# A change to a kernel

A Trainium2 kernel in raw Bass. Each change is traced through the code before it is run; then its result is given, and at the end why.

## The kernel

This version passes the check below. Parts that the changes do not touch are left out, as marked.

~~~python
from contextlib import ExitStack
import concourse.bass as bass
from concourse import mybir
ALU = mybir.AluOpType
ACT = mybir.ActivationFunctionType
F32 = mybir.dt.float32
BF16 = mybir.dt.bfloat16
I32 = mybir.dt.int32
U32 = mybir.dt.uint32
U16 = mybir.dt.uint16
AX = mybir.AxisListType
P = 128
GC = 7
TURN = 4
L = 16
# ... lines 16 to 22 stand in the diff
SLOPE = 0.2
LN_EPS = 1e-6
RES_EPS = 1e-5
MASKED = -1e38
WHOLE = 12582912.0
LOWEST = -1e37
def sizes(n_nodes, n_edges):
    used = -(-n_edges // P)
    blocks = -(-n_nodes // P)
    passes = max(-(-used // TILES), 2)
    tiles = (passes + 2) * TILES
    chunks = -(-used // SA)
    bucket_groups = -(-((used + blocks) // GC + blocks + 1) // TURN) * TURN
    return dict(used=used, tiles=tiles, blocks=blocks, gp=-(-used // P), passes=passes, most_passes=max(chunks * blocks, passes) + 2,
                chunks=chunks, rec_tiles=bucket_groups * GC, sum_tiles=used + SA)
def build(nc, a, n_nodes, n_edges):
    z = sizes(n_nodes, n_edges)
    NT, NB, GP, RT, EP, NPM, NCH = (z[n] for n in ("tiles", "blocks", "gp", "rec_tiles", "passes", "most_passes", "chunks"))
    USED, NTA = z["used"], z["sum_tiles"]
    NH = NB + 1
    D = a["x"].shape[1]
    DE0 = a["edge64"].shape[2]
    W0 = D + DE0
    KC = D // P
    HW = D + 2
    NS = NT // L
    NGC = RT // GC
# ... lines 50 to 52 left out
    FAR = 4096.0
    DST = 1 << (NB * P - 1).bit_length()
    NBP = NB + NB % 2
    N2 = 2 * NBP
    assert N2 <= P
    nodetab = nc.dram_tensor("nodetab", [NH * P, HW], F32, kind="Internal").ap()
    x1_rows = nc.dram_tensor("x1_rows", [NH * P, D], F32, kind="Internal").ap()
    recs = nc.dram_tensor("recs", [2 * SPAN, 1], F32, kind="Internal").ap()
    with ExitStack() as top:
        def sb(name, shape, dt=F32, ctx=top):
            return ctx.enter_context(nc.sbuf_tensor(name, shape, dt))
        def sem(name, ctx=top):
            return ctx.enter_context(nc.semaphore(name))
        def clear_after(ctx):
            taken = nc.snapshot_sems()
            def clear():
                nc.clear_and_free_semaphores(nc.allocated_since(taken))
                nc.all_engine_barrier()
            ctx.callback(clear)
        def stage_sem(name):
            return nc.alloc_semaphore(name=name)
        pairs = [top.enter_context(nc.psum_tensor(f"bank{i}", [P, 1024], F32)) for i in range(4)]
        banks = [pairs[i // 2][:, i % 2 * 512:(i % 2 + 1) * 512] for i in range(8)]
        opened = sem("opened")
        def wait_alone(eng, *waits):
            waits = [(on, eng.to_reg(count)) for on, count in waits]
            eng.wait_ge(opened, 1)
            for on, count in waits:
                eng.wait_ge(on, count)
        def in_pairs(t):
            return t.rearrange("p t (c w) -> p t c w", w=2)
        def pairs_over(row, many):
            pairs = row.rearrange("p (c w) -> p c w", w=2)
            return pairs.unsqueeze(1).to_broadcast([P, many, row.shape[1] // 2, 2])
        def over_pairs(two, wide):
            return two.unsqueeze(2).to_broadcast([P, two.shape[1], wide // 2, 2])
        iota = sb("iota", [P, P])
        lane = sb("lane", [P, 1])
        ident = sb("ident", [P, P])
        ones = sb("ones", [P, P])
        c_turns = sb("c_turns", [P, 2], I32)
        c_block = sb("c_block", [P, NGC], I32)
        at_all = sb("at_all", [P, NS + U], I32)
        at_rel = sb("at_rel", [P, NS])
        left = sb("left", [P, NS])
        dump = sb("dump", [P, 1])
        q_start = sb("q_start", [P, NS], I32)
        q_end = sb("q_end", [P, NS], I32)
        redo = sb("redo", [P, 1], I32)
        passes = sb("passes", [P, 1], I32)
        below_bf = sb("below_bf", [P, P], BF16)
        ident_bf = sb("ident_bf", [P, P], BF16)
        ones_bf = sb("ones_bf", [P, P], BF16)
        iota_one = sb("iota_one", [P, P])
        one_up = sb("one_up", [P, P], BF16)
        iota_b = sb("iota_b", [P, NBP], BF16)
        p_all = sb("p_all", [P, NH])
        mid = top.enter_context(ExitStack())
# ... lines 111 to 120 left out
        with ExitStack() as ctx:
# ... lines 122 to 187 left out
            PACK = 512 // NB
# ... lines 189 to 191 left out
            def _(sp):
                sp.dma_start(dst_g[:], a["dst_groups"]).then_inc(idx_in, 16)
                sp.dma_start(dst_i[:], a["dst"]).then_inc(idx_in, 16)
                sp.dma_start(hi_i[:], a["src"]).then_inc(idx_in, 16)
                sp.dma_start(src_i[:], a["src"][:, 0:NTA]).then_inc(idx_in, 16)
                sp.wait_ge(blank_ready, 1)
                for n in range(2):
                    sp.dma_start(recs[n * SPAN:(n + 1) * SPAN, :].rearrange("(p t) w -> p (t w)", p=P), blank[:]).then_inc(blanked, 16)
                sp.wait_ge(blanked, 2 * 16)
# ... lines 201 to 210 left out
            def _(pe):
# ... lines 212 to 217 left out
                for g in range(NS):
                    pe.wait_ge(here_ready, g + 1)
                    bank, at = banks[g // PACK % 2], g % PACK * NB
                    if g % PACK == 0 and g >= 2 * PACK:
                        pe.wait_ge(kept, g // PACK - 1)
                    for t in range(L):
                        ins = nc.tensor.matmul(bank[:, at:at + NB], ones_bf[:], here[g % 2][:, t, 0:NB], start=(t == 0), stop=(t == L - 1))
# ... lines 225 to 388 left out
        with ExitStack() as ctx:
# ... lines 390 to 398 left out
            rows = sb("rows", [P, SA, W0], F32, ctx)
            row["a_edge"], row["ew_b"] = rows[:, 0, 0:D], rows[:, 1, 0:D]
            hot = [sb(f"hot{u}", [P, max(SUMS), P], F32, ctx) for u in range(HR)]
            picked = [sb(f"picked{j}", [P, max(SUMS)], I32, ctx) for j in range(NB_SUMS)]
# ... lines 403 to 429 left out
            s_cur = sb("s_cur", [P, W0], F32, ctx)
# ... lines 431 to 449 left out
            x_in = [sem(f"x_in{j}", ctx) for j in range(NB_SUMS)]
            e_in = [sem(f"e_in{j}", ctx) for j in range(NB_SUMS)]
            o = {n: sem(n, ctx) for n in (
                "y_ready", "logit_ready", "hb_ready", "tri_ready", "tri_kept", "paired", "looked", "halved", "ranked",
                "slot_ready", "tagged_ready", "sorted", "rows_ready", "at_ready", "summed", "hot_ready",
# ... lines 455 to 468 left out
            SORT, TURNED, S_PS = banks[4][:, 0:3 * N2], banks[4][0:N2, 3 * N2:3 * N2 + P], banks[5][:, 0:W0]
            assert 3 * N2 + P <= 512
            Y0, LOG0, SUM0 = 2 * EB, max(n - kk for kk, n in enumerate(SINCE)), NB_SUMS
            STARTS = [sum(SUMS[:j]) for j in range(NB_SUMS)]
            BATCH = [j for j, n in enumerate(SUMS) for _ in range(n)]
            FIRST, LAST = 3, 30
            SUM_AT = [FIRST + s * (LAST - FIRST + 1) // SA for s in range(SA)]
            def count_of(eng):
                return eng.value_load(passes[0:1, 0:1], min_val=EP, max_val=NPM - 1)
            def block_at(eng, p):
                return eng.value_load(block_i[:, bass.ds(p, 1)], min_val=0, max_val=NB)
            def tile_at(eng, p):
                return eng.value_load(tile_i[:, bass.ds(p, 1)], min_val=0, max_val=USED)
            def edges_at(eng, p):
                return eng.value_load(edges_i[:, bass.ds(p, 1)], min_val=0, max_val=EP + 1)
            @block.sync
            def _(sp):
                def load(dst, src):
                    sp.dma_start(dst, src).then_inc(w_in, 16)
                load(w_edge[:, 0:D], a["ew_W"])
                for n, name in enumerate(("a_tgt", "a_nbr", "a_edge")):
                    load(row[name], a["a_W"][n:n + 1, :].to_broadcast([P, D]))
                for name in ("w_b", "ew_b", "aggr_scale", "aggr_bias", "out_scale", "out_bias"):
                    load(row[name], a[name].to_broadcast([P, D]))
                load(ab_col[:], a["a_b"].to_broadcast([P, 1]))
                for c in range(KC):
                    load(w_msg[:, c, :], a["W_message"][c * P:(c + 1) * P, :])
                    load(w_node[:, c, :], a["w_W"][c * P:(c + 1) * P, :])
                    for n in range(3):
                        load(w_mlp[:, n, c, :], a[f"mlp_W{n}"][c * P:(c + 1) * P, :])
                load(w_msg[0:DE0, KC, :], a["W_message"][D:D + DE0, :])
                for n in range(3):
                    load(b_mlp[:, n, :], a[f"mlp_b{n}"])
                def load_x(p):
                    sp.wait_ge(nx["x1"], p)
                    d = block_at(sp, p)
                    sp.dma_start(x_blk[:], a["x"][bass.ds(d * P, P), :]).then_inc(nx["x"], 16)
                n = count_of(sp)
                with sp.Fori(0, n) as p:
                    e = edges_at(sp, p)
                    t0 = tile_at(sp, p)
                    for c in range(TILES // EB):
# ... lines 511 to 519 stand in the diff
                wait_alone(sp, (nx["tab_out"], n * 16 + 16))
            W_LOADS = 1 + 3 + 6 + 1 + KC * 5 + 1 + 3
            @block.gpsimd
            def _(pool):
                p_ = nc.gpsimd
                def write(p, u):
                    wait_alone(pool, (o["rows_ready"], p * U + (u + 1)), (o["at_ready"], p * U + (u + 1)), (rows_out, p * (U * 16) + u * 16))
                    pool.indirect_dma_start(out=recs, out_offset=bass.IndirectOffsetOnAxis(ap=at_now[u][0:N2, :].bitcast(U32), axis=0),
                                            in_=out_rows[u][0:N2, :], in_offset=None).then_inc(rows_out, 16)
                def gathers(p, *batches):
                    for j in batches:
                        wait_alone(pool, (o["picked_ready"], p * NB_SUMS + (j + 1)), (o["summed"], p * NB_SUMS + (j + 1)))
                        for s in range(SUMS[j]):
                            pool.indirect_dma_start(
                                out=rows[:, STARTS[j] + s, 0:D], out_offset=None, in_=a["x"],
                                in_offset=bass.IndirectOffsetOnAxis(ap=picked[j][:, s:s + 1].bitcast(U32), axis=0),
                            ).then_inc(x_in[j], 16)
                for u in range(U):
                    p_.memset(out_rows[u][:], 0.0).then_inc(o["rows_ready"], 1)
                n = count_of(pool)
# ... lines 540 to 548 stand in the diff
                pool.wait_ge(rows_out, n * (U * 16) + 2 * U * 16)
            @block.tensor
            def _(pe):
                pe.wait_ge(w_in, W_LOADS * 16)
                pe.wait_ge(consts, 1)
                mm = nc.tensor.matmul
                def edge(p, kk):
                    c = kk // EB
                    if kk % EB == 0:
                        pe.wait_ge(f_in[c % 2], p * (TILES // EB // 2 * 16) + (c // 2 + 1) * 16)
                    if kk % 2 == 0:
                        pe.wait_ge(o["seeded"], p * TILES + (kk + 2))
                    y = logits_of(kk)
                    f0 = kk % (2 * EB)
                    mm(y, feats[:, f0 * P:(f0 + 1) * P], w_edge[:], start=False, stop=True, skip_group_check=True
                       ).then_inc(o["y_ready"], 1)
                def add_rows(p, kk):
                    for s in range(SA):
                        if SUM_AT[s] != kk:
                            continue
                        j = BATCH[s]
                        if s == 0:
                            pe.wait_ge(nx["s"], p + 1)
                        if s == STARTS[j]:
                            size = SUMS[j] * 16
                            pe.wait_ge(x_in[j], p * size + size)
                            pe.wait_ge(e_in[j], p * 16 + 16)
                            pe.wait_ge(o["hot_ready"], p * NB_SUMS + (j + 1))
                        ins = mm(S_PS, hot[j % HR][:, s - STARTS[j], :], rows[:, s, :], start=(s == 0), stop=(s == SA - 1),
                                 skip_group_check=True)
                        if s == STARTS[j] + SUMS[j] - 1:
                            ins.then_inc(o["summed"], 1)
# ... lines 581 to 586 left out
                def sort(w, u, tiles, last=False):
# ... lines 588 to 594 left out
                    for t in tiles:
                        at = u * L + t
                        ins = mm(SORT, slot[:, at, :], tagged[:, at, :, :, :].rearrange("p n f b -> p (n f b)"), start=(t == 0),
# ... lines 598 to 605 left out
                def turn_s(d):
# ... lines 607 to 609 left out
                    nc.tensor.transpose(TR[0:DE0, KC * P:(KC + 1) * P], s_cur[:, D:W0], ident[:]).then_inc(nx["sps"], 1)
# ... lines 611 to 633 left out
                    pe.wait_ge(nx["res2"], d + 1)
                    turn(ND, lambda c: h_t[:, c, :], "back")
                def turn_x1(d):
                    pe.wait_ge(nx["x1"], d + 1)
                    turn(YT, lambda c: x1_cur[:, c * P:(c + 1) * P], "x1ps")
                def hidden(d):
                    pe.wait_ge(nx["x1t"], d + 1)
                    for c in range(KC):
                        ins = mm(ND[:, 0:D], x1_t[:, c, :], w_node[:, c, :], start=(c == 0), stop=(c == KC - 1))
                    ins.then_inc(nx["hid"], 1)
                node = {3: turn_s, 5: messages, 10: turn_h0, 12: layer(0, "h0t"), 15: layer(1, "res0"), 18: layer(2, "res1"), 21: back,
                        28: turn_x1, 30: hidden}
                def body(p):
                    for kk in range(TILES):
                        edge(p, kk)
                        add_rows(p, kk)
                        for u, first in enumerate((4, 12)):
                            if first <= kk < first + 4:
                                sort(p, u, tuple(range((kk - first) * 4, (kk - first) * 4 + 4)))
                        if kk == 9:
                            triangle(p)
                        if kk in (9, 17):
                            turn_rows(p, (9, 17).index(kk))
                        if kk in node:
                            node[kk](p)
                for bank in LOGITS:
                    ins = mm(bank[:, 0:D + 2], ones[:], w_edge[:], start=True, stop=True)
                ins.then_inc(o["primed"], 1)
                n = count_of(pe)
                with pe.Fori(0, n) as p:
                    body(p)
                steps = [node[kk] for kk in sorted(node)]
                steps[0](n)
                steps[1](n)
                sort(n, 0, tuple(range(L)), last=True)
                steps[2](n)
                turn_rows(n, 0)
                steps[3](n)
                sort(n, 1, tuple(range(L)), last=True)
                steps[4](n)
                turn_rows(n, 1)
                for step in steps[5:]:
                    step(n)
            @block.scalar
            def _(act):
                act.wait_ge(w_in, W_LOADS * 16)
                act.wait_ge(consts, 1)
                s = nc.scalar
                AHEAD = 3
                def seed(p, kk):
                    act.wait_ge(o["logit_ready"], p * TILES + (kk - SINCE[kk % TILES] + 1 + LOG0))
                    s.copy(logits_of(kk), b_edge[:]).then_inc(o["seeded"], 1)
                def keep_triangle(p):
                    act.wait_ge(o["tri_ready"], p + 1)
                    act.wait_ge(o["turned"], p * U + 1)
                    s.copy(starts[:].rearrange("p u b -> p (u b)"), TRI).then_inc(o["tri_kept"], 1)
                def place(w, u, e):
                    act.wait_ge(rows_out, w * (U * 16) + (u + 1) * 16)
                    s.copy(at_now[u][:], at_all[:, bass.ds(e * U + u, 1)]).then_inc(o["at_ready"], 1)
                def key_pairs(p, e):
                    act.wait_ge(o["tagged_ready"], p + 1)
                    s.copy(key_two[:], key[:, :, bass.ds(e * TILES, TILES)].unsqueeze(3).to_broadcast([P, 3, TILES, 2])
                           ).then_inc(o["keys_ready"], 1)
                def pick(p, j, tile):
                    if not isinstance(p, int):
                        act.wait_ge(o["summed"], p * NB_SUMS + (j + 1))
                    s.copy(picked[j][:, 0:SUMS[j]], src_i[:, bass.ds(tile + STARTS[j], SUMS[j])]).then_inc(o["picked_ready"], 1)
                SUM_KK = [SUM_AT[at] for at in STARTS]
                pick_at = {(SUM_KK[j + 1] + 2 if j + 1 < NB_SUMS else TILES - 1): j for j in range(NB_SUMS)}
# ... lines 703 to 715 left out
                    s.copy(h_t[:].rearrange("p c n -> p (c n)"), YT).then_inc(nx["h0t"], 1)
                def lift_h0(d):
                    act.wait_ge(nx["h0t"], d + 1)
                    for m in range(KC):
                        ins = s.activation(lifted[:, m, :], h_t[:, m, :], ACT.Identity, bias=b_mlp[:, 0, m:m + 1])
                    ins.then_inc(nx["lift0"], 1)
                def lift_h1(d):
                    act.wait_ge(nx["res0"], d + 1)
                    for m in range(KC):
                        ins = s.activation(lifted[:, m, :], h_t[:, m, :], ACT.Identity, bias=b_mlp[:, 1, m:m + 1])
                    ins.then_inc(nx["lift1"], 1)
                def take_x1(d):
                    act.wait_ge(nx["x1ps"], d + 1)
                    s.copy(x1_t[:].rearrange("p c n -> p (c n)"), YT).then_inc(nx["x1t"], 1)
                    at = block_at(act, d)
                    act.dma_start(x1_rows[bass.ds(at * P, P), :], x1_cur[:]).then_inc(nx["x1_out"], 16)
                def take_p(d):
                    at = block_at(act, d)
                    act.wait_ge(nx["tab"], d + 1)
                    act.dma_start(nodetab[bass.ds(at * P, P), :], tab[:]).then_inc(nx["tab_out"], 16)
                    s.activation(p_all[:, bass.ds(at, 1)], p_cur[:], ACT.Identity, bias=ab_col[:, 0:1]).then_inc(nx["p"], 1)
                def deviation(*norms):
                    def fn(d):
                        for n in norms:
                            act.wait_ge(nx["var"], d * 3 + n + 1)
                            s.activation(std[:], mv[:, 1:2], ACT.Sqrt, bias=eps[n][:, 0:1]).then_inc(nx["std"], 1)
                    return fn
                node = {4: take_s, 7: deviation(0), 11: take_h0, 12: lift_h0, 15: lift_h1, 23: deviation(1), 25: deviation(2),
                        29: take_x1, 31: take_p}
                def body(p, e, tile):
                    for kk in range(TILES):
                        seed(p, kk + AHEAD)
                        if kk in (9, 13):
                            place(p, (9, 13).index(kk), e)
                        if kk == 6:
                            key_pairs(p, e)
                        if kk in pick_at:
                            pick(p + 1, pick_at[kk], tile)
                        if kk in (8, 16):
                            pack(p, (8, 16).index(kk))
                        if kk in (10, 18):
                            keep_rows(p, (10, 18).index(kk))
                        if kk == 10:
                            keep_triangle(p)
                        if kk in node:
                            node[kk](p)
                s.activation(std[:], eps[0][:], ACT.Sqrt, bias=eps[0][:, 0:1]).then_inc(nx["root"], 1)
                act.wait_ge(nx["root"], 1)
                act.wait_ge(o["primed"], 1)
                for kk in range(AHEAD):
                    seed(0, kk)
                for u in range(U):
                    s.copy(at_now[u][:], dump[:]).then_inc(o["at_ready"], 1)
                tile = tile_at(act, 0)
                for j in range(NB_SUMS):
                    pick(0, j, tile)
                n = count_of(act)
                with act.Fori(0, n) as p:
                    e = edges_at(act, p)
                    tile = tile_at(act, p + 1)
                    body(p, e, tile)
                e = edges_at(act, n)
                for u in range(U):
                    place(n, u, e)
                steps = [node[kk] for kk in sorted(node)]
                steps[0](n)
                steps[1](n)
                pack(n, 0)
                steps[2](n)
                keep_rows(n, 0)
                steps[3](n)
                pack(n, 1)
                steps[4](n)
                keep_rows(n, 1)
                for step in steps[5:]:
                    step(n)
                wait_alone(act, (nx["p"], n + 1), (nx["x1_out"], n * 16 + 16))
            @block.vector
            def _(dve):
                v = nc.vector
                done = [0]
                def link(ins):
                    done[0] += 1
                    ins.then_inc(dve_done, 1)
                    dve.wait_ge(dve_done, done[0])
                flat = "p t n -> p (t n)"
                junk = hot[0][:].rearrange(flat)[:, 0:D]
                link(v.memset(tab[:], 1.0))
                for n, e in enumerate((LN_EPS, LN_EPS, RES_EPS)):
                    link(v.memset(eps[n][:], e))
                link(v.tensor_tensor(not_after[:], iota[:, 0:L].unsqueeze(1).to_broadcast([P, L, L]),
# ... lines 807 to 828 left out
                def find(p, at):
                    wait_alone(dve, (o["tagged_ready"], p + 1))
                    v.tensor_tensor(in_pairs(hb[:]), pairs_over(iota_b[:], TILES), over_pairs(hi_two[:, bass.ds(at, TILES), :], NBP),
# ... lines 832 to 842 left out
                def in_lane(p, u, at):
                    pairs = hi_two[:, bass.ds(at + u * L, L), :]
                    v.tensor_tensor(in_pairs(parts[:, u * L:(u + 1) * L, NBP:NBP + L]), pairs_over(hi_f[:, bass.ds(at + u * L, L)], L),
# ... lines 846 to 883 left out
                def split_logits(w, at):
                    wait_alone(dve, (o["logit_ready"], w * TILES + LOG0))
                    v.tensor_tensor(r_rest[:], r_cur[:], r_cur[:].bitcast(BF16)[:, 1::2], ALU.subtract).then_inc(o["parts_ready"], 1)
                    v.tensor_copy(r_all[:, bass.ds(at, TILES)], r_cur[:])
                    v.tensor_copy(r_two[:, 0, :, :], upper(r_cur))
                    wait_alone(dve, (o["parts_ready"], w * 2 + 1))
                    v.tensor_copy(r_two[:, 1, :, :], upper(r_rest))
                    v.tensor_tensor(r_two[:, 2, :, :], r_rest[:].unsqueeze(2).to_broadcast([P, TILES, 2]), upper(r_rest), ALU.subtract
                                    ).then_inc(o["parts_ready"], 1)
                    wait_alone(dve, (o["parts_ready"], w * 2 + 2))
# ... lines 894 to 901 left out
                def base_of(p):
                    v.tensor_copy(base_cur[:], base_go[:, bass.ds(p, 1), 0]).then_inc(o["base_ready"], 1)
                def local(p, tile):
                    wait_alone(dve, (o["base_ready"], p + 1))
                    v.tensor_scalar(rel[:], dst_f[:, bass.ds(tile, SA)], base_cur[:, 0:1], None, ALU.subtract
                                    ).then_inc(o["rel_ready"], 1)
                    wait_alone(dve, (o["rel_ready"], p + 1))
                def go_on(p):
                    v.tensor_copy(go[:], base_go[:, bass.ds(p, 1), 1]).then_inc(o["go_ready"], 1)
                def one_hot(p, j):
                    if not isinstance(p, int):
                        dve.wait_ge(o["summed"], p * NB_SUMS + (j - HR + 1 + SUM0))
                    shape = [P, SUMS[j], P]
                    at = STARTS[j]
                    v.tensor_tensor(hot[j % HR][:, 0:SUMS[j], :], iota[:].unsqueeze(1).to_broadcast(shape),
                                    rel[:, at:at + SUMS[j]].unsqueeze(2).to_broadcast(shape), ALU.is_equal).then_inc(o["hot_ready"], 1)
                def take_sums(p):
                    dve.wait_ge(o["summed"], p * NB_SUMS + (NB_SUMS + SUM0))
# ... lines 920 to 957 left out
                def out_sum(d):
                    dve.wait_ge(nx["back"], d + 1)
                    step(d, v.tensor_tensor(u2[:], ND[:, 0:D], x_blk[:], ALU.add))
                    measure(d)
                def out_norm(d):
                    scaled(d, 1)
                    step(d, v.scalar_tensor_tensor(u2[:], u2[:], mv[:, 0:1], row["out_scale"], ALU.subtract, ALU.mult))
                    step(d, v.scalar_tensor_tensor(u2[:], u2[:], rstd[:, 0:1], row["out_bias"], ALU.mult, ALU.add))
                    step(d, v.tensor_tensor(u2[:], u2[:], x_blk[:], ALU.add))
                    measure(d)
                def last_norm(d):
                    scaled(d, 2)
                    dve.wait_ge(nx["p"], d)
                    v.tensor_scalar(x1_cur[:], u2[:], mv[:, 0:1], rstd[:, 0:1], ALU.subtract, ALU.mult).then_inc(nx["x1"], 1)
                def table(d):
                    dve.wait_ge(nx["hid"], d + 1)
                    dve.wait_ge(nx["tab_out"], d * 16)
                    step(d, v.tensor_tensor(u2[:], ND[:, 0:D], row["w_b"], ALU.add))
                    step(d, v.scalar_tensor_tensor(tab[:, 0:D], u2[:], SLOPE, u2[:], ALU.mult, ALU.max))
                    step(d, v.tensor_tensor_reduce(u2[:], tab[:, 0:D], row["a_nbr"], 1.0, 0.0, ALU.mult, ALU.add,
                                                   tab[:, D:D + 1]))
                    step(d, v.tensor_tensor_reduce(u2[:], tab[:, 0:D], row["a_tgt"], 1.0, 0.0, ALU.mult, ALU.add,
                                                   p_cur[:]))
                    v.memset(stats[:], 0.0).then_inc(nx["tab"], 1)
                    assert count[0] == NDV, count[0]
                node = {5: add_x, 7: first_norm, 12: residual(0), 15: residual(1), 18: residual(2), 21: out_sum, 23: out_norm, 25: last_norm,
                        30: table}
                SUM_KK = [SUM_AT[s] for s in STARTS]
                hot_at = {SUM_KK[j - 2] + 1: j for j in range(2, NB_SUMS)}
                def body(p, e, tile):
                    at = e * TILES
                    split_logits(p, at)
                    for kk in range(TILES):
                        edge(p, kk)
                        if kk < 3:
                            tag_logits(p, kk)
                        if kk == 3:
                            find(p, at)
                        if 4 <= kk < 7:
                            totals(p, kk - 4)
                        if kk in (7, 8):
                            in_lane(p, kk - 7, at)
                        if kk in (9, 10):
                            up_to_here(p, kk - 9)
                        if kk in (12, 13):
                            look_up(p, kk - 12)
                        if kk == 14:
                            halve(p)
                        if kk == 15:
                            halve_again(p)
                        if kk == 16:
                            rank_of(p)
                        if kk == 17:
                            rank_pairs(p)
                        if kk in (18, 21, 26, 28):
                            slots(p, (18, 21, 26, 28).index(kk))
                        if kk in (17, 20, 25):
                            tag_keys(p, (17, 20, 25).index(kk))
                        if kk in hot_at:
                            one_hot(p, hot_at[kk])
                        if kk in node:
                            node[kk](p)
                        if kk == 22:
                            base_of(p + 1)
                            go_on(p)
                        if kk == 23:
                            local(p + 1, tile)
                        if kk == 24:
                            one_hot(p + 1, 0)
                        if kk == 27:
                            one_hot(p + 1, 1)
                        if kk == 30:
                            take_sums(p)
                dve.sem_inc(o["y_ready"], Y0)
                dve.sem_inc(o["logit_ready"], LOG0)
                dve.sem_inc(o["summed"], SUM0)
                dve.sem_inc(o["slot_ready"], 4)
                dve.sem_inc(nx["s"], 1)
                tile = tile_at(dve, 0)
                base_of(0)
                local(0, tile)
                one_hot(0, 0)
                one_hot(0, 1)
                n = count_of(dve)
                with dve.Fori(0, n) as p:
                    e = edges_at(dve, p)
                    tile = tile_at(dve, p + 1)
                    count[0] = 0
                    body(p, e, tile)
                e = edges_at(dve, n)
                split_logits(n, e * TILES)
                for m in range(3):
                    tag_logits(n, m)
                count[0] = 0
                for kk in sorted(node):
                    node[kk](n)
        early.close()
        with ExitStack() as ctx:
            clear_after(ctx)
            hb = sb("hb_again", [P, L, NB], BF16, ctx)
            hf = sb("hf_again", [P, NB, L + 1], F32, ctx)
            keep = sb("keep_again", [P, NB, L + 1], BF16, ctx)
            upto = sb("upto_again", [P, NB, L + 1], F32, ctx)
            mine = sb("mine_again", [P, L, NB], F32, ctx)
            rank = sb("rank_again", [P, L], F32, ctx)
            slot = sb("slot_again", [P, L, P], F32, ctx)
            tagged = sb("tagged_again", [P, L, 2, NBP], F32, ctx)
            key_now = sb("key_now", [P, L], F32, ctx)
            out_rows = sb("rows_again", [P, P], F32, ctx)
            rel = sb("rel_again", [P, 1], F32, ctx)
            rem = sb("rem", [P, 1], F32, ctx)
            any_left = sb("any_left", [P, 1], F32, ctx)
            at_f = sb("at_f", [P, 1], F32, ctx)
            at_now = sb("at_again", [P, 1], I32, ctx)
            found = stage_sem("found")
            tri_ready = stage_sem("tri_again")
            step_done = stage_sem("step_again")
            slot_ready = stage_sem("slot_again_ready")
            sorted_ready = stage_sem("sorted_again_ready")
            rows_ready = stage_sem("rows_again_ready")
# ... lines 1078 to 1082 left out
            def redone(eng, group, again):
                n = eng.value_load(redo[0:1, 0:1], min_val=1, max_val=NS)
                with eng.Fori(0, n) as g:
                    lo = eng.value_load(q_start[0:1, bass.ds(g, 1)], min_val=0, max_val=NS * (L + 1))
                    hi = eng.value_load(q_end[0:1, bass.ds(g, 1)], min_val=1, max_val=NS * (L + 1))
                    group(g)
                    with eng.Fori(lo, hi) as q:
                        again(q)
            @block.vector
            def _(dve):
# ... lines 1093 to 1097 left out
                def group(g):
# ... lines 1099 to 1104 left out
                    tiles = bass.ds(g * L, L)
# ... lines 1106 to 1118 left out
                    step(v.tensor_tensor(tagged[:, :, 1, 0:NB], hb[:], r_all[:, bass.ds(g * L + TILES, L)].unsqueeze(2).to_broadcast(cells),
                                         ALU.mult))
                    assert count[0] == NG_STEPS
                def q_now(g):
                    return dve.value_load(q_start[0:1, bass.ds(g, 1)], min_val=0, max_val=NS * (L + 1))
# ... lines 1124 to 1158 left out
            def _(pool):
                p = nc.gpsimd
                def group(g):
                    lo = pool.value_load(q_start[0:1, bass.ds(g, 1)], min_val=0, max_val=NS * (L + 1))
                    p.tensor_copy(rel[:], at_rel[:, bass.ds(g, 1)]).then_inc(place_step, 1)
                    p.tensor_copy(rem[:], left[:, bass.ds(g, 1)]).then_inc(place_step, 1)
# ... lines 1165 to 1182 left out
                with pool.Fori(0, n) as g:
                    lo = pool.value_load(q_start[0:1, bass.ds(g, 1)], min_val=0, max_val=NS * (L + 1))
                    hi = pool.value_load(q_end[0:1, bass.ds(g, 1)], min_val=1, max_val=NS * (L + 1))
                    group(g)
                    with pool.Fori(lo, hi) as q:
# ... lines 1188 to 1191 left out
        with ExitStack() as ctx:
# ... lines 1193 to 1221 left out
            summed = sems("weighted")
# ... lines 1223 to 1236 left out
            def wait_group(eng, sems, i, u, n=0, step=(1, 1)):
                i, u = back(i, u, n)
                eng.wait_ge(sems[u], i * step[0] + step[1])
            def turns(eng, step):
                n = eng.value_load(c_turns[0:1, 0:1], min_val=2, max_val=NGC // TURN)
                last = eng.value_load(c_turns[0:1, 1:2], min_val=1, max_val=NGC // TURN)
                for u in range(TURN):
                    step(0, u, first=min(u, 2), ends=0)
                with eng.Fori(1, n) as i:
# ... lines 1246 to 1249 left out
            def block_of(eng, i, u):
                at = i.with_bounds(min_val=0, max_val=NGC // TURN - 1) if not isinstance(i, int) else i
                return eng.value_load(c_block[0:1, bass.ds(at * TURN + u, 1)], min_val=0, max_val=NB)
            def tile0(i, u):
                at = i.with_bounds(min_val=0, max_val=NGC // TURN - 1) if not isinstance(i, int) else i
                return at * (TURN * GC) + u * GC
            @block.sync
            def _(sp):
                for n in range(2):
                    sp.dma_start(staged[:, n, :, :], recs[n * SPAN:(n + 1) * SPAN, :].rearrange("(c p w) o -> p c (w o)", p=P, w=P)
                                 ).then_inc(recs_in, 16)
                sp.dma_start(x1_all[:], x1_rows[0:NB * P, :].rearrange("(b p) w -> p b w", p=P)).then_inc(x1_in, 16)
                sp.wait_ge(decoded, 4)
                n = sp.value_load(c_turns[0:1, 0:1], min_val=2, max_val=NGC // TURN)
                with sp.Fori(0, n) as i:
                    for u in range(TURN):
                        sp.wait_ge(nbr_in[u], i * (GC * 16))
                        sp.dma_start(nbr_idx[u][:], nbr_all[:, bass.ds(tile0(i, u), GC)]).then_inc(idx_in[u], 16)
                sp.wait_ge(x1_in, 16)
            @block.gpsimd
            def _(pool):
                n = pool.value_load(c_turns[0:1, 0:1], min_val=2, max_val=NGC // TURN)
                with pool.Fori(0, n) as i:
                    for u in range(TURN):
                        for k in range(GC):
                            wait_alone(pool, (idx_in[u], i * 16 + 16), (summed[u], i))
# ... lines 1276 to 1280 left out
            def _(pe):
# ... lines 1282 to 1292 left out
                def weigh(i, u, first):
# ... lines 1294 to 1299 left out
                    ins.then_inc(summed[u], 1)
# ... lines 1301 to 1318 left out
            def _(act):
                s = nc.scalar
                def place_logits(i, u):
                    wait_group(act, logit_ready, i, u)
                    act.wait_ge(summed[u], i)
# ... lines 1324 to 1327 left out
                def decays(i, u):
                    wait_group(act, max_steps, i, u, step=NEW)
                    here = m_all[:, bass.ds(block_of(act, i, u), 1)]
# ... lines 1331 to 1345 left out
            def _(dve):
# ... lines 1347 to 1361 left out
                def mask(i, u):
                    dve.wait_ge(x_ready[u], i)
                    for k in range(GC):
                        v.tensor_scalar(off[:, u * GC + k, :], iota_bf[:], lane_f[:, bass.ds(tile0(i, u) + k, 1)], MASKED,
                                        ALU.not_equal, ALU.mult)
                def logits(i, u):
                    dve.wait_ge(nbr_in[u], (i + 1) * (GC * 16))
                    v.tensor_tensor(logit[u][:], r_at[:, bass.ds(tile0(i, u), GC)],
                                    nbr[:, u * GC:(u + 1) * GC, D], ALU.add).then_inc(logit_ready[u], 1)
                def maximum(i, u, first):
# ... lines 1372 to 1374 left out
                    p_here = p_all[:, bass.ds(d, 1)]
# ... lines 1376 to 1378 left out
                    v.scalar_tensor_tensor(m_new[u][:], best[u][:], p_here, m_all[:, bass.ds(d, 1)], ALU.add,
# ... lines 1380 to 1389 left out
                def add(i, u, first):
                    here = o_all[:, bass.ds(block_of(dve, i, u), 1), :].squeeze(1)
                    wait_group(dve, summed, i, u)
# ... lines 1393 to 1409 left out
        with ExitStack() as ctx:
# ... lines 1411 to 1420 left out
            summed = sem("summed_f", ctx)
# ... lines 1422 to 1430 left out
            SPANS = [(b, min(b + 7, NB)) for b in range(0, NB, 7)]
# ... lines 1432 to 1434 left out
            def _(sp):
                for c, (b0, b1) in enumerate(SPANS):
                    sp.wait_ge(res_ready, c + 1)
                    full = min(b1, NB - 1)
                    if full > b0:
                        sp.dma_start(a["out"][b0 * P:full * P, :].rearrange("(b p) w -> p b w", p=P), rows_of(b0, full)
                                     ).then_inc(out_done, 16)
                    if b1 == NB:
                        sp.dma_start(a["out"][(NB - 1) * P:n_nodes, :], o_all[0:LAST, NB - 1, 0:D]).then_inc(out_done, 16)
                sp.wait_ge(out_done, (len(SPANS) + (1 if SPANS[-1][1] - SPANS[-1][0] > 1 else 0)) * 16)
            @block.gpsimd
            def _(pool):
                for c, (b0, b1) in enumerate(SPANS):
                    pool.wait_ge(bent, c + 1)
                    nc.gpsimd.tensor_tensor(rows_of(b0, b1), rows_of(b0, b1), x1_all[:, b0:b1, :], ALU.add).then_inc(summed, 1)
# ... lines 1450 to 1476 left out
            def _(dve):
                v = nc.vector
                def bend(c):
                    rows = rows_of(*SPANS[c])
                    dve.wait_ge(scaled, c + 1)
                    v.scalar_tensor_tensor(rows, rows, SLOPE, rows, ALU.mult, ALU.max).then_inc(bent, 1)
                def measure(c):
                    b0, b1 = SPANS[c]
                    dve.wait_ge(summed, c + 1)
# ... lines 1486 to 1510 left out
def layout(f):
# ... lines 1512 to 1521 left out
    ins = dict(
# ... lines 1523 to 1526 left out
        edge64=np.ascontiguousarray(e64.reshape(z["sum_tiles"], P, -1).transpose(1, 0, 2)),
# ... lines 1528 to 1555 left out
~~~

## The check

Each version is built for the chip and then run in the instruction-level simulator with its race detector on. The run must end, and the outputs must be finite and agree with the reference within bounds. A version can fail by a data race, a semaphore race, a deadlock, NaN or inf, wrong values, a read of memory that it has not written, or a refusal by the build. The simulator fills memory that was never written with NaN and refuses most reads of bytes that still belong to an earlier tile.

## Change 1, to the kernel above

~~~diff
--- before.py
+++ after.py
@@ -16,7 +16,7 @@
 U = 2
 TILES = L * U
 EB = 4
-SUMS = (5, 5, 5, 4, 4, 4, 4, 4)
+SUMS = (7, 7, 7, 7, 7)
 HR = 4
 SA = sum(SUMS)
 NB_SUMS = len(SUMS)
@@ -511,9 +511,10 @@
                         sp.wait_ge(o["y_ready"], p * TILES + (c * EB - EB + Y0))
                         sp.dma_start(feats[:, c % 2 * EB * P:(c % 2 + 1) * EB * P],
                                      a["edge128"][:, bass.ds(e * (TILES * P) + c * EB * P, EB * P)]).then_inc(f_in[c % 2], 16)
-                        j, at = c, STARTS[c]
-                        sp.wait_ge(o["summed"], p * NB_SUMS + (j + 1))
-                        sp.dma_start(rows[:, at:at + SUMS[j], D:W0], a["edge64"][:, bass.ds(t0 + at, SUMS[j]), :]).then_inc(e_in[j], 16)
+                        if c < NB_SUMS:
+                            j, at = c, STARTS[c]
+                            sp.wait_ge(o["summed"], p * NB_SUMS + (j + 1))
+                            sp.dma_start(rows[:, at:at + SUMS[j], D:W0], a["edge64"][:, bass.ds(t0 + at, SUMS[j]), :]).then_inc(e_in[j], 16)
                         if c == 0:
                             load_x(p)
                 load_x(n)
@@ -540,9 +541,9 @@
                 with pool.Fori(0, n) as p:
                     gathers(p, 0)
                     write(p, 0)
-                    gathers(p, 1, 2)
+                    gathers(p, 1)
                     write(p, 1)
-                    gathers(p, 3, 4, 5, 6, 7)
+                    gathers(p, 2, 3, 4)
                 for m in range(2):
                     for u in range(U):
                         write(n + m, u)
~~~

### Trace

1. The diff, hunk by hunk.
 - Hunk 1 sets `SUMS = (7, 7, 7, 7, 7)`. It alters `NB_SUMS` (8 to 5), `max(SUMS)` (5 to 7), `STARTS`, `BATCH`, `SUM0`, the shapes of `hot` and `picked`, the number of `x_in` and `e_in` semaphores, and all counts over `summed`, `hot_ready` and `picked_ready`.
 - Hunk 2 guards the `edge64` load in the sync loop with `c < NB_SUMS`; it touches `rows[..., D:W0]` and `e_in[j]`.
 - Hunk 3 regroups `gathers` on gpsimd around `write(p, 1)`; it touches `rows[..., 0:D]`, `picked` and `x_in`.

2. Derived sizes. `SA` was 5+5+5+4·5 = 35 and is now 5·7 = 35, so `rows`, `rel`, `NTA`, `chunks` and `SUM_AT` are unchanged. `STARTS` = 0, 7, 14, 21, 28. With `SUM_AT[s] = 3 + s*28//35`, `SUM_KK` = 3, 8, 14, 19, 25. The batches end at s = 6, 13, 20, 27, 34, at kk 7, 13, 19, 24, 30.

3. Space. Each `hot` goes from 5·128·4 = 2560 to 3584 bytes per partition, 4096 more over four buffers; `picked` shrinks a little. The allocations beside them are in left-out lines, so no total can be formed. No refusal follows from printed lines.

4. Does the sync loop still load every batch once? c runs 0 to 7, and j = 0 to 4 load at c = 0 to 4. For c = 4, `y_ready` must reach p·32 + 16 − 4 + 8 = p·32 + 20, which is 12 real tiles past the start of the pass because of `dve.sem_inc(o["y_ready"], Y0)`. PE needs `e_in[4]` at kk 25, so this load is early enough. The wait `summed >= p*5 + j + 1`, with the preset of 5, means that batch j of pass p−1 was summed. In pass 0 the values 1 to 5 are met by the preset. The rewriting of `rows` is therefore held, and `e_in[j]` rises by 16 a pass, as `p * 16 + 16` asks.

5. Do the gathers match? Batches 0; 1; 2, 3, 4 cover all five. Each puts 7·16 = 112 on `x_in[j]`, and PE waits `p * size + size` with size = 112. The wait on `summed` is the same as in step 4. `write(p, 0)` and `write(p, 1)` need `rows_ready` of p·2+1 and p·2+2, which the two memsets already supply for pass 0. `gathers(p, 1)` between them needs a pick made in the previous pass or the prologue, so it cannot hold `write(p, 1)` on something of this pass. No cycle appears there.

6. Picks on the scalar engine. `pick_at` has keys 10, 16, 21, 27, 31 for j = 0 to 4, all distinct. `pick(p+1, j)` waits `summed >= (p+1)*5 + j + 1`, which is j+1 real batches of pass p. Batch 4 finishes at PE kk 30 and its pick is at kk 31. For the other picks, the batch ends at kk 7, 13, 19, 24, ahead of the picks. `picked[j]` is separate for each j, and the gathers of batch j land before PE sums it, because PE waits `x_in[j]`. That closes the reuse of `picked`.

7. The one-hot ring is next, since `HR = 4` was not altered. `one_hot` writes `hot[j % HR]`. With eight batches the ring index over the passes was (8p + j) % 4 = j % 4, so the user before was always four batches earlier. With five, the sequence of buffers is 0, 1, 2, 3, 0 and then again 0, 1, 2, 3, 0. Batch 4 of pass p and batch 0 of pass p+1 are neighbours in the same `hot[0]`. Does the wait know this?

8. The wait is `dve.wait_ge(o["summed"], p * NB_SUMS + (j - HR + 1 + SUM0))`.
 - `one_hot(p, 4)`: 5p + 4 − 3 + 5, which is 5p + 1 real batches. Batch 0 of pass p, the previous user of `hot[0]`, is summed. Sound.
 - `one_hot(p+1, 0)`: 5(p+1) − 3 + 5, which is 5p + 2 real batches. Batches 0 and 1 of pass p are summed. The previous user is batch 4 of pass p, which would need 5p + 5. The wait is three short.
 - `one_hot(p+1, 1)`: 5p + 3 real batches, and `hot[1]` was last used by batch 1. Sound.
 - j = 2 and 3 in pass p have their own buffers' old users in pass p−1, counts 5p − 1 + 1 and 5p + 0 + 1 − 1 onward; those users are batches 2 and 3 of pass p−1, that is 5p − 2 and 5p − 1 batches, and the waits ask for at least those. Sound.

9. Step 8's numbers for j = 2 and 3 are loose. The real counts are 5p + 2 − 3 = 5p − 1 against 5p − 2 needed, and 5p + 3 − 3 = 5p against 5p − 1. The finding for j = 0 stands.

10. Does some other line order the DVE write of `hot[0]` after PE's batch 4? `hot_at` = {4: 2, 9: 3, 15: 4}, so in pass p = 0 DVE writes batch 4 into `hot[0]` at kk 15. At kk 24 it runs `one_hot(p + 1, 0)` into the same buffer. PE reads `hot[0][:, s - 28, :]` for s = 28 to 34 at kk 25 to 30, each time after `edge(p, kk)`. PE's only matching wait is `hot_ready >= p*5 + 5`, already met by the write at kk 15. DVE's `edge(p, 24)` is in left-out lines, but it deals with tile 24, and PE issues batch 4 only after the edge of tile 25. Nothing printed waits for batch 4 before `take_sums` at kk 30, which needs 5p + 5 real batches and comes after the write on DVE's queue.

11. The other direction: is PE held until the new write is finished? `hot_ready` after it is 5p + 6, which PE asks for only at batch 0 of pass p+1. The first batch 4 matmuls at kk 25 can run while DVE is still writing. PE and DVE are independent engines, and the Trainium skill's overview says that unsynchronised access to the same memory is a real hazard. Whichever comes first, the write and those reads are unordered. If DVE is ahead, batch 4 is also summed with the one-hot of the next pass's batch 0, which would give wrong sums, a later symptom of the same fault.

12. Does it occur on the first trip? `passes` is at least 2, and even on the last pass `one_hot(p + 1, 0)` runs. Pass 0 already contains the pair of accesses, at kk 24 on DVE and kk 25 on PE. The counts do not depend on the data.

13. Possible deadlock: every wait asks for fewer batches than are done by then. `take_sums` at kk 30 needs batch 4, whose last matmul is issued at PE kk 30, as with the old split, since `SUM_AT[34]` is unchanged. No cycle is found.

14. Weighing. Loads, gathers and picks keep their counts. The ring of four with five batches makes `hot[0]` shared by batch 4 and the next pass's batch 0, with a wait three batches short. The unordered overwrite is met in pass 0, before any output can be compared, so the race is forecast ahead of wrong values. A space refusal remains possible only through unseen sizes.

Verdict before the run: it fails with a data race (chance of passing: 4 in 100).

### Result

The version failed with a data race.

~~~text
RaceCondition: Single-core race (core 0)
WRITE(hot0) without proper synchronization with prior op READ(hot0) which is PE instruction #1829, but this WRITE is only synchronized with PE instructions through #1826.
Prior Instruction I-3168 :  PE Matmult wait:S[hot_ready]>=R[PE_tmp_3165] out=[dt.float32@bank2_set+512:[[1024, 128], [1, 320]]] in=[dt.float32@rows_set+8960:[[11200, 128], [1, 320]], dt.float32@hot0_set:[[896, 128], [1, 128]]] start_tensor_calc=False stop_tensor_calc=False tile_size=(128, 128) tile_position=(0, 0) 
Current Instruction I-4276 : DVE TensorTensor wait:S[summed]>=R[DVE_tmp_4273] out=[dt.float32@hot0_set:[[896, 128], [1, 896]]] in=[dt.float32@iota_set:[[128, 128], [0, 7], [1, 128]], dt.float32@rel_set:[[35, 128], [1, 7], [0, 128]]] op=AluOpType.is_equal  update:S[hot_ready]++1
~~~

## Trying a fix

Step 8 found this fault, and step 10 placed it. The WRITE is `one_hot(p + 1, 0)`, I-4276. The READ, I-3168 (PE #1829), takes batch 4 from `hot0`; rows offset 8960 is 28 times 320. The wait on `summed` reaches only #1826.

~~~diff
--- before.py
+++ after.py
@@ -912,5 +912,5 @@
                 def one_hot(p, j):
                     if not isinstance(p, int):
-                        dve.wait_ge(o["summed"], p * NB_SUMS + (j - HR + 1 + SUM0))
+                        dve.wait_ge(o["summed"], p * NB_SUMS + (max(j - HR + 1, 0) + SUM0))
                     shape = [P, SUMS[j], P]
                     at = STARTS[j]
@@ -1024,10 +1024,9 @@
                         if kk == 23:
                             local(p + 1, tile)
-                        if kk == 24:
-                            one_hot(p + 1, 0)
-                        if kk == 27:
-                            one_hot(p + 1, 1)
                         if kk == 30:
                             take_sums(p)
+                        if kk == 31:
+                            one_hot(p + 1, 0)
+                            one_hot(p + 1, 1)
                 dve.sem_inc(o["y_ready"], Y0)
                 dve.sem_inc(o["logit_ready"], LOG0)
~~~

Batch 0 of the next pass now waits for 5p + 5 real batches, so every read of `hot0` is done. Left at kk 24, that wait would stall DVE until PE's kk 30 and likely deadlock; at kk 31 `take_sums` has already asked for it. Moving both calls keeps `hot_ready` in batch order, and PE needs them only at kk 3 and 8. No bytes are added. Left-out waits are the remaining risk. Chance of passing: 87 in 100.

The patched version passed the check.

The run confirms that the race is gone; the patched version was not run on a chip. The patch cures the fault, giving up the overlap of `one_hot` for batches 0 and 1 with the sums at kk 24 to 30. Neither hunk was tested alone.

False: "The wait on `summed` reaches only #1826". That wait reaches batch 1's end at kk 13; another wait, likely in left-out `edge`, orders #1826. "likely deadlock" can be shown from printed lines: PE's `turn_x1` at kk 28 waits for `nx["x1"]`, which DVE's `last_norm` gives only at kk 25.

## Why change 1 failed

A buffer may be overwritten only after its true last user is summed, and a wait that counts back `HR` batches finds that user only if the ring continues unbroken over the pass boundary. With eight batches it did: the same line asked for 8p + 5 real batches, exactly through batch 4.

The rule comes from the code's ring. On a chip, batch 4 could be multiplied by the wrong one-hot (not run).

The trace in hindsight. Steps 7, 8 and 10 reached the real cause; step 8's 5p + 2 against 5p + 5 decided it.

False: step 8 gives "5p − 1 + 1" for j = 2; the wait is 5p − 1 real batches, as step 9 corrects. Step 13 says "every wait asks for fewer batches than are done by then"; `pick(p + 1, 0)` at kk 10 asks for 5p + 1, and by PE's kk 10 only batch 0 of the pass is done, so they are equal. No deadlock follows, and the patched version ran to its end.

Step 10's words on DVE's `edge(p, 24)` rested on left-out lines; the message settles that those waits fall short of the read. Step 3's space doubt is settled, since the build went through; the patched version adds no bytes.

To carry over. When the number of batches per pass changes over a ring indexed by `j % HR`, check that it remains a multiple of the ring size, or recount each wait across the pass boundary against the buffer's true last user.
